# A change to a kernel

A Trainium2 kernel in raw Bass. Each change is traced through the code before it is run; then its result is given, and at the end why.

## The inputs

From the reference program:

~~~python
kernel_name = 'mk_conv_seq_d1_conv_nchw1024_735131'
_drawn_inputs = setup_inputs
def setup_inputs(seed: int = 0):
    np.random.seed(seed)
    _w = jnp.asarray
    def _rec_inputs():
        import jax
        import jax.numpy as jnp
        _gk = jax.random.key(seed)
        x = -0.0003929 + 0.9999 * jax.random.normal(jax.random.fold_in(_gk, 1), (16, 1024, 32, 32), jnp.float32)
        return x
    x = _rec_inputs()
    def _L0_conv_setup():
        import jax, jax.numpy as jnp
        import numpy as np
        import math
        B, CIN, CP, H, W = (16, 1024, 512, 32, 32)
        ORDER = 2
        GAMMA = 0.0001
        EPS = 1e-05
        def _rbf_kernel(t, p, g):
            b, c, h, w = t.shape
            n = c * h * w
            tf = t.reshape(b, n)
            pf = p.reshape(b, n)
            gf = g.reshape(b, n)
            beta = math.exp(-2.0 * GAMMA)
            alphas = [math.sqrt((2.0 * GAMMA) ** o / math.factorial(o) * beta) for o in range(ORDER + 1)]
            t_taylor = jnp.stack([jnp.float32(a) * tf ** o for o, a in enumerate(alphas)], axis=1)
            p_taylor = jnp.stack([jnp.float32(a) * pf ** o for o, a in enumerate(alphas)], axis=1)
            att = jnp.einsum('bkn,bn->bk', p_taylor, gf)
            out = jnp.einsum('bk,bkn->bn', att, t_taylor)
            return out.reshape(b, c, h, w)
        key = jax.random.key(seed)
        k = jax.random.split(key, 5)
        x = jax.random.normal(k[0], (B, CIN, H, W), dtype=jnp.float32)
        s_in = 1.0 / math.sqrt(CIN)
        s_p = 1.0 / math.sqrt(CP)
        Wt = jax.random.normal(k[1], (CP, CIN), dtype=jnp.float32) * s_in
        Wp = jax.random.normal(k[2], (CP, CIN), dtype=jnp.float32) * s_in
        Wg = jax.random.normal(k[3], (CP, CIN), dtype=jnp.float32) * s_in
        Wz = jax.random.normal(k[4], (CIN, CP), dtype=jnp.float32) * s_p
        gn_w = jnp.ones((CIN,), dtype=jnp.float32)
        gn_b = jnp.zeros((CIN,), dtype=jnp.float32)
        return {'x': x, 'Wt': Wt, 'Wp': Wp, 'Wg': Wg, 'Wz': Wz, 'gn_w': gn_w, 'gn_b': gn_b}
    _L0_conv_all = _L0_conv_setup()
    _L0_conv_in = {k: v for k, v in _L0_conv_all.items() if k in ('Wt', 'Wp', 'Wg', 'Wz', 'gn_w', 'gn_b', )}
    del _L0_conv_all
    return {
        "x": x,
        "L0_conv_Wt": _L0_conv_in["Wt"],
        "L0_conv_Wp": _L0_conv_in["Wp"],
        "L0_conv_Wg": _L0_conv_in["Wg"],
        "L0_conv_Wz": _L0_conv_in["Wz"],
        "L0_conv_gn_w": _L0_conv_in["gn_w"],
        "L0_conv_gn_b": _L0_conv_in["gn_b"],
    }
def setup_inputs(seed=0):
    import zlib
    import numpy as np
    out = dict(_drawn_inputs(seed))
    spreads = {'L0_conv_gn_w': (1.0, 0.2), 'L0_conv_gn_b': (0.0, 0.1)}
    factors = {'L0_conv_Wt': 8.0, 'L0_conv_Wp': 8.0}
    for name, (base, spread) in spreads.items():
        noise = np.random.default_rng([zlib.crc32(name.encode()), seed]).standard_normal(out[name].shape)
        drawn = base * np.exp(spread * noise) if base else spread * noise
        out[name] = jnp.asarray(drawn.astype(out[name].dtype))
    for name, factor in factors.items():
        out[name] = (out[name] * factor).astype(out[name].dtype)
    return out
~~~

## The kernel

This version passes the check below. Parts that the changes do not touch are left out, as marked.

~~~python
import math
from contextlib import ExitStack
import concourse.bass as bass
from concourse import mybir
P = 128
NB, CIN, CP, HW = 16, 1024, 512, 1024
EPS = 1e-5
GAMMA = 1e-4
HALF = 512
NH = HW // HALF
KX = CIN // P
KY = CP // P
MZ = CIN // P
PAIRS = KX // 2
SLICES = KX // 2
SET = 4
NFIN = 4
STAGES = 7
KB = KX // 2
R11, R12, R21, R22, RT = range(5)
B_FROM = (R11, RT, R21, R12, R11, RT, R22)
A_ORDER = (0, 5, 1, 2, 6, 3, 4)
# ... lines 23 to 31 stand in the diff
PAIR_AT = {C11: 0, C22: 2, C21: 4, C12: 6}
ALPHA2 = [(2 * GAMMA) ** o / math.factorial(o) * math.exp(-2 * GAMMA) for o in range(3)]
# ... lines 34 to 39 left out
def rbf_nonlocal_block(nc, x, wt_t, wpg_t, wz, wz_t, gn_w, gn_b, out):
    x_v = x.rearrange("b (k p) h w -> b p k (h w)", p=P)
    out_v = out.rearrange("b (m p) h w -> b p m (h w)", p=P)
# ... lines 43 to 47 left out
    with ctx:
        def sb(name, shape, dt=FP32):
            return ctx.enter_context(nc.sbuf_tensor(name, shape, dt))
# ... lines 51 to 62 stand in the diff
        x_lo = sb("x_lo", [P, 4, HALF], FP32R)
        wz_split = sb("wz_split", [P, 4 * STAGES, HALF], FP32R)
        fin_0 = sb("fin_0", [P, 2, HW])
        y_hi = sb("y_hi", [P, 4, HALF], FP32R)
        y_lo = sb("y_lo", [P, 4, HALF], FP32R)
# ... lines 68 to 71 left out
        fin = [buf[:, i, :] for buf in (fin_0, fin_1) for i in range(2)]
        last_fin = [x_raw[:, i, :, :].rearrange("p k n -> p (k n)") for i in range(2)]
        last_fin += [y_raw[:, 2 * i:2 * i + 2, :].rearrange("p k n -> p (k n)") for i in range(2)]
        Y11, Y21 = [y_raw[:, 0:2, :], y_raw[:, 4:6, :]], [y_raw[:, 2:4, :], y_raw[:, 6:8, :]]
        Y12, Y22, YT = (y_raw[:, i:i + 2, :] for i in (8, 10, 12))
# ... lines 77 to 105 left out
        res_landed = [sem(f"res_landed{i}") for i in range(NFIN)]
        last_landed = [sem(f"last_landed{i}") for i in range(NFIN)]
        out_landed = [sem(f"out_landed{i}") for i in range(NFIN)]
        wz_landed = sem("wz_landed")
        gn_landed = sem("gn_landed")
# ... lines 111 to 116 stand in the diff
        b_used = sem("b_used")
        prod_done = sem("prod_done")
# ... lines 119 to 134 left out
        x_lo_ready = sem("x_lo_ready")
# ... lines 136 to 138 left out
        w_ready = sem("w_ready")
        y_hi_ready = sem("y_hi_ready")
        y_lo_ready = sem("y_lo_ready")
        y_summed = sem("y_summed")
        z_done = sem("z_done")
        z1_copied = sem("z1_copied")
        z_read = sem("z_read")
# ... lines 146 to 157 left out
        LAST = NB - 1
        G_STEPS = 8
        @block.sync
        def _(sp):
            def load_b(b):
# ... lines 163 to 166 left out
                sp.dma_start(flat_t[:, 4 * R21:4 * R21 + 4, :], x_v[b, :, KB:KX, 0:HALF]).then_inc(b_landed[R21], 16)
                sp.wait_ge(b_lo_ready, done + 4 * 3 + 4)
                sp.sem_inc(sp_waited, 1)
                sp.dma_start(flat_t[:, 4 * R12:4 * R12 + 4, :], x_v[b, :, 0:KB, HALF:HW]).then_inc(b_landed[R12], 16)
                sp.wait_ge(b_lo_ready, done + 4 * 4 + 4)
                sp.sem_inc(sp_waited, 1)
                sp.dma_start(flat_t[:, 4 * R11:4 * R11 + 4, :], x_v[b, :, 0:KB, 0:HALF]).then_inc(b_landed[R11], 16)
# ... lines 174 to 182 left out
            def load_res(b, n):
                slot = n % NFIN
                if not (isinstance(b, int) and b == 0 and n < NFIN):
                    sp.wait_ge(out_landed[slot], 16 * (b * (MZ // NFIN) + n // NFIN))
                sp.dma_start(fin[slot], x_v[b, :, ROWS[n], :]).then_inc(res_landed[slot], 16)
            for k in range(KB):
                sp.dma_start(a11_raw[:, k, :], wpg_v[:, k, 0, :]).then_inc(a_first[k], 16)
                sp.dma_start(flat_t[:, 4 * R11 + k, :], x_v[0, :, k, 0:HALF]).then_inc(b_first[k], 16)
            for c, sems in ((0, (b12_early, a22_early, b22_early, a21_early)),
                            (2, (b_landed[R12], a22_landed, b_landed[R22], a21_landed))):
                sp.dma_start(flat_t[:, 4 * R12 + c:4 * R12 + c + 2, :],
                             x_v[0, :, c:c + 2, HALF:HW]).then_inc(sems[0], 16)
                sp.dma_start(a22_raw[:, c:c + 2, :], wpg_v[:, KB + c:KB + c + 2, 1, :]).then_inc(sems[1], 16)
                sp.dma_start(flat_t[:, 4 * R22 + c:4 * R22 + c + 2, :],
                             x_v[0, :, KB + c:KB + c + 2, HALF:HW]).then_inc(sems[2], 16)
                sp.dma_start(a21_raw[:, c:c + 2, :], wpg_v[:, c:c + 2, 1, :]).then_inc(sems[3], 16)
            sp.dma_start(a12_raw, wpg_v[:, KB:KX, 0, :]).then_inc(a12_landed, 16)
            sp.dma_start(flat_t[:, 4 * R21:4 * R21 + 4, :], x_v[0, :, KB:KX, 0:HALF]).then_inc(b_landed[R21], 16)
# ... lines 201 to 213 left out
            sp.dma_start(z11_raw, wzt_v[:, 0:KZ, 0:HALF]).then_inc(az_landed[0], 16)
            sp.dma_start(z22_raw, wzt_v[:, KZ:KY, HALF:CIN]).then_inc(az_landed[1], 16)
            sp.dma_start(z21_raw, wzt_v[:, 0:KZ, HALF:CIN]).then_inc(az_landed[2], 16)
            sp.dma_start(z12_raw, wzt_v[:, KZ:KY, 0:HALF]).then_inc(az_landed[3], 16)
            load_x(0, 0, 2)
            load_x(0, 0, 3)
            sp.wait_ge(att_reduced, NB)
# ... lines 221 to 225 left out
            def body(b):
# ... lines 227 to 231 left out
                else:
                    for n in range(NFIN, MZ):
                        load_res(b - 1, n)
                for q in range(1, PAIRS):
                    load_x(b + 1, 1, q)
                for n in range(NFIN):
                    load_res(b, n)
# ... lines 239 to 254 stand in the diff
            for slot in range(NFIN):
                sp.wait_ge(out_landed[slot], 16 * NB * (MZ // NFIN))
        @block.tensor
        def _(pe):
# ... lines 259 to 261 left out
                return nc.tensor.matmul(bank, lo_w, hi_x, start=False, stop=last, skip_group_check=resumed)
            def stage(b, j, odd):
# ... lines 264 to 270 stand in the diff
                        if k == 0 and j == 0 and not (isinstance(b, int) and b == 0):
                            pe.wait_ge(bank_read, READS * (b - 1) + READ_AT[C21] + i + 1)
                        elif k == 0 and j == 1 and not (isinstance(b, int) and b == 0):
                            pe.wait_ge(bank_read, READS * (b - 1) + READ_AT[C12] + i + 1)
                        elif k == 0 and j == 2:
                            pe.wait_ge(p1_copied, SET * b + i + 1)
                        elif k == 0 and j == 3:
                            pe.wait_ge(bank_read, READS * b + READ_AT[P6_SUM] + i + 1)
                        elif k == 0 and j == 4 and i % 2 == 0:
                            pe.wait_ge(pair_summed, 8 * b + PAIR_AT[C11] + i // 2 + 1)
                        elif k == 0 and j == 5:
# ... lines 282 to 289 stand in the diff
                            mm.then_inc(prod_done, 1)
# ... lines 291 to 295 left out
            def t_group(b, h, use):
                half = 2 * b + h
                for k in range(KX):
                    if k % 2 == 0:
                        if isinstance(b, int) and b == 0 and h == 0:
                            pe.wait_ge(w_lo_ready, k // 2 + 1)
                        pe.wait_ge(x_lo_ready, PAIRS * half + k // 2 + 1)
                    for i in range(SET):
                        if k == 0 and isinstance(b, int) and b == 0:
                            pe.wait_ge(bank_read, READS * LAST + READ_AT[(C21, C12)[h]] + i + 1)
                            if h == 1 and i == 0:
                                pe.wait_ge(coef_ready, 1)
# ... lines 308 to 314 stand in the diff
                        if k == KX - 1:
                            mm.then_inc(t_done, 1)
                    if k % 2 == 1 and k < KX - 1:
                        mm.then_inc(x_used, 1)
                    if isinstance(b, int) and b == 0 and h == 0 and k == KX // 2:
                        pe.wait_ge(consts_ready, 1)
                        pe.wait_ge(att_reduced, NB)
                        nc.tensor.matmul(SET_B[0][:, 0:3 * NB], ones[:, :],
                                         att_sum[:, :, :].rearrange("p b j -> p (b j)"),
# ... lines 324 to 348 stand in the diff
                            mm.then_inc(z_done, 1)
            pg_image(0, 0)
            pg_image(1, 1)
            with pe.Fori(1, NB // 2) as c:
                pg_image(2 * c, 0)
                pg_image(2 * c + 1, 1)
            def body(b, odd, last=False):
                t_group(b, 1, banks[1 - odd])
# ... lines 357 to 363 stand in the diff
            body(1, 1)
            with pe.Fori(1, NB // 2 - 1) as c:
                body(2 * c, 0)
                body(2 * c + 1, 1)
            body(LAST - 1, 0)
            body(LAST, 1, last=True)
        @block.scalar
# ... lines 371 to 377 stand in the diff
                    act.wait_ge(b_first[k], 16)
                elif j == 0:
                    act.wait_ge(b_landed[R11], 16 * b)
                elif j in (2, 6):
# ... lines 382 to 395 left out
                nc.scalar.copy(b_hi[:, k, :], flat_t[:, 4 * B_FROM[j] + k, :]).then_inc(b_hi_ready, 1)
# ... lines 397 to 404 stand in the diff
            def copy_g(b, n, odd):
                act.wait_ge(prod_done, SET * (STAGES * b + 2) + 2 * n + 2)
                if isinstance(b, int) and b == 0:
                    act.wait_ge(a_lo_ready, STAGES * KB)
# ... lines 409 to 414 left out
            def pg_image(b, odd, last=False):
                for j in range(STAGES):
                    if isinstance(b, int) and b == 0:
                        if j == 0:
# ... lines 419 to 434 stand in the diff
                        if j == 1:
                            copy_p1(b, k, odd)
                        elif j == 3 and k < 2:
                            copy_g(b, k, odd)
                        if j < STAGES - 1 and not (isinstance(b, int) and b == 0 and j == 0):
# ... lines 440 to 445 left out
            def split_w(s):
                act.wait_ge(w_landed[s], 16)
                act.wait_ge(prod_done, SET * (STAGES * LAST + 2))
                nc.scalar.copy(w_hi[:, s, :], z_sb[:, s, :]).then_inc(w_hi_ready, 1)
            def split_x(b, h, q):
                n = PAIRS * (2 * b + h) + q
                act.wait_ge(x_landed[q % 2], 16 * (PAIRS // 2 * (2 * b + h) + q // 2) + 16)
                if isinstance(n, int) and n < 2:
                    act.wait_ge(prod_done, SET * (STAGES * LAST + 3))
                elif q >= 2:
                    act.wait_ge(x_used, (PAIRS - 1) * (2 * b + h) + q - 1)
                elif q == 0:
                    act.wait_ge(x_used, (PAIRS - 1) * (2 * b + h))
                else:
                    act.wait_ge(t_done, KY * (2 * b + h))
                at = 2 * (q % 2)
                nc.scalar.copy(x_hi[:, at:at + 2, :], x_raw[:, q % 2, :, :]).then_inc(x_hi_ready, 1)
            def t_to_u(b, h, odd):
                for i in range(SET):
                    n = SET * (2 * b + h) + i
                    act.wait_ge(t_done, n + 1)
                    if i == 0:
                        if h == 0 and not (isinstance(b, int) and b < 2):
                            act.wait_ge(z_done, SET * STAGES * (b - 1))
                        elif h == 1 and not (isinstance(b, int) and b == 0):
                            act.wait_ge(z_done, SET * STAGES * b)
# ... lines 472 to 474 left out
                    block_of_w = (Y12, Y22)[i // 2] if h else (Y11, Y21)[i // 2][odd]
                    nc.scalar.activation(block_of_w[:, i % 2, :], banks[(odd, 1 - odd)[h]][i][:, :], ACT.Identity,
                                         bias=coef[:, b, 1:2], scale=coef[:, b, 2:3]).then_inc(u_ready, 1)
# ... lines 478 to 483 stand in the diff
                    elif j == 6:
                        act.wait_ge(w_ready, SET * (2 * b + 2))
# ... lines 486 to 496 stand in the diff
                    act.wait_ge(z_done, SET * STAGES * b + i + 1)
                    if isinstance(b, int) and b == 0:
                        act.wait_ge(az_lo_ready, KZ * STAGES)
                    else:
                        act.wait_ge(fin_scaled, MZ * (b - 1) + i + 1)
# ... lines 502 to 517 stand in the diff
                for k in range(KZ):
# ... lines 519 to 525 stand in the diff
            with act.Fori(1, NB // 2 - 1) as c:
                pg_image(2 * c, 0)
                pg_image(2 * c + 1, 1)
            pg_image(LAST - 1, 0)
            pg_image(LAST, 1, last=True)
# ... lines 531 to 546 left out
            def body(b, odd, last=False):
# ... lines 548 to 558 left out
                if not last:
                    split_x(b + 1, 0, 0)
# ... lines 561 to 568 stand in the diff
                    split_x(b + 1, 0, 2)
                if not first:
                    finish(b - 1, 2, 4)
                if not last:
# ... lines 573 to 579 stand in the diff
                    y_split(b, j, odd)
# ... lines 581 to 595 left out
        def _(dve):
            def a_split(raw, j, chunks=range(KB)):
                for k in chunks:
                    if j in (1, 5):
# ... lines 600 to 607 stand in the diff
                                        op).then_inc(a_summed, 1)
            def b_split(b, j, k):
                dve.wait_ge(b_hi_ready, KB * (STAGES * b + j) + k + 1)
                nc.vector.tensor_tensor(b_lo[:, k, :], flat_t[:, 4 * B_FROM[j] + k, :],
                                        b_hi[:, k, :].bitcast(FP32), ALU.subtract).then_inc(b_lo_ready, 1)
# ... lines 613 to 628 left out
            def evacuate(b, what, k, odd):
                if what == P6_SUM:
                    if k == 0:
                        dve.wait_ge(p1_copied, SET * b + SET)
                        if isinstance(b, int) and b == 0:
                            dve.wait_ge(a_lo_ready, 5 * KB)
# ... lines 635 to 637 left out
                elif what == P67_SUM:
                    if k == 0:
                        if isinstance(b, int) and b == 0:
                            dve.wait_ge(a_lo_ready, 6 * KB)
# ... lines 642 to 651 left out
                elif what in (C22, C21, C12):
                    buf = {C22: sum67, C21: p1_buf, C12: sum6}[what]
# ... lines 654 to 669 left out
            def pg_image(b, odd, last=False):
                for j in range(STAGES):
# ... lines 672 to 696 stand in the diff
                        if j > 0:
                            evacuate(b, j - 1, k, odd)
                        elif not (isinstance(b, int) and b == 0):
                            evacuate(b - 1, C12, k, 1 - odd)
                        if j < STAGES - 1 and not (isinstance(b, int) and b == 0 and j == 0):
# ... lines 702 to 710 left out
            def split_w(s):
                dve.wait_ge(w_hi_ready, s + 1)
                nc.vector.tensor_tensor(w_lo[:, s, :], z_sb[:, s, :], w_hi[:, s, :].bitcast(FP32),
                                        ALU.subtract).then_inc(w_lo_ready, 1)
            def split_x(b, h, q):
                dve.wait_ge(x_hi_ready, PAIRS * (2 * b + h) + q + 1)
                at = 2 * (q % 2)
                nc.vector.tensor_tensor(x_lo[:, at:at + 2, :], x_raw[:, q % 2, :, :],
                                        x_hi[:, at:at + 2, :].bitcast(FP32), ALU.subtract).then_inc(x_lo_ready, 1)
            def u_to_w(b, h, odd):
                for i in range(SET):
                    dve.wait_ge(u_ready, SET * (2 * b + h) + i + 1)
# ... lines 723 to 748 stand in the diff
                bias = 0.0 if j in (1, 3) else z_bias[:, m:m + 1]
                nc.vector.scalar_tensor_tensor(out=dst, in0=bank, scalar=bias, in1=src, op0=ALU.add,
                                               op1=ALU.add).then_inc(z_read, 1)
            def z_stats(b, j, tiles=range(SET)):
# ... lines 753 to 759 stand in the diff
                                       z_sb[:, m, half * HALF:(half + 1) * HALF]).then_inc(z_stat, 1)
            def image_stats(b):
                dve.wait_ge(z_stat, 16 * b + 16)
                if not (isinstance(b, int) and b == 0):
# ... lines 764 to 766 left out
            def bias(b):
                if not (isinstance(b, int) and b == 0):
                    dve.wait_ge(z_read, Z_READS * b)
# ... lines 770 to 783 stand in the diff
                                                   scalar=scale_a[:, m:m + 1], in1=row,
                                                   op0=ALU.mult, op1=ALU.add).then_inc(fin_scaled, 1)
            def az_split(raw, j):
                for k in range(KZ):
                    dve.wait_ge(az_hi_ready, KZ * A_ORDER.index(j) + k + 1)
                    nc.vector.tensor_tensor(wz_split[:, 4 * j + KZ + k, :], raw[:, k, :],
                                            wz_split[:, 4 * j + k, :].bitcast(FP32),
                                            ALU.subtract).then_inc(az_lo_ready, 1)
            def az_sum(dst, in0, in1, op):
# ... lines 793 to 799 stand in the diff
            pg_image(1, 1)
            with dve.Fori(1, NB // 2 - 1) as c:
                pg_image(2 * c, 0)
                pg_image(2 * c + 1, 1)
            pg_image(LAST - 1, 0)
# ... lines 805 to 816 left out
            dve.wait_ge(az_lo_ready, 2 * KZ)
# ... lines 818 to 833 left out
            def body(b, odd, last=False):
# ... lines 835 to 840 left out
                if first:
                    az_split(z12_raw, 2)
                    dve.wait_ge(az_lo_ready, 4 * KZ)
# ... lines 844 to 863 left out
                if not last:
                    split_x(b + 1, 0, 0)
# ... lines 866 to 879 stand in the diff
                    split_x(b + 1, 0, 2)
# ... lines 881 to 901 stand in the diff
                        z_stats(b, (2, 4, 5)[j - 4])
            body(0, 0)
            body(1, 1)
            with dve.Fori(1, NB // 2 - 1) as c:
# ... lines 906 to 915 left out
        def _(pool):
# ... lines 917 to 920 left out
            def channel_factors(b):
# ... lines 922 to 935 left out
                if not (isinstance(b, int) and b == 0):
                    pool.wait_ge(fin_done, MZ * b)
# ... lines 938 to 945 left out
            def b_sums(b):
                for c in range(2):
# ... lines 948 to 952 left out
                    b_sum(R11, R12, R11, c, ALU.subtract)
                    if isinstance(b, int) and c == 0:
                        pool.wait_ge(b22_early, 16)
                    else:
# ... lines 957 to 962 stand in the diff
                for c in range(2):
                    pool.wait_ge(b_landed[R21], 16 * b + 16)
                    pool.wait_ge(b_lo_ready, KB * (STAGES * b + 1) + 2 * c + 2)
                    b_sum(RT, R21, RT, c, ALU.subtract)
            b_sums(0)
            with pool.Fori(1, NB) as b:
# ... lines 969 to 985 stand in the diff
            pool.wait_ge(gn_landed, 32)
            channel_factors(0)
            y_sums(1, 1)
            with pool.Fori(1, NB // 2 - 1) as c:
                channel_factors(2 * c - 1)
                y_sums(2 * c, 0)
                channel_factors(2 * c)
                y_sums(2 * c + 1, 1)
# ... lines 994 to 1000 stand in the diff
    import numpy as _np
# ... lines 1002 to 1022 left out
~~~

## The check

Each version is built for the chip and then run in the instruction-level simulator with its race detector on. The run must end, and the outputs must be finite and agree with the reference within bounds. A version can fail by a data race, a semaphore race, a deadlock, NaN or inf, wrong values, a read of memory that it has not written, or a refusal by the build. The simulator fills memory that was never written with NaN and refuses most reads of bytes that still belong to an earlier tile. The race detector takes semaphore waits and drains, with what follows from them, as order. Queue order serves between TensorE's matmuls and transposes, except in the row-tile case below; on another engine it does not order a compute instruction's write after an earlier compute instruction's read, whatever the distance. It also counts as data races, when nothing orders them, two engines on one PSUM bank and 32-partition quadrant, reads included; two matmuls from different row tiles of one tiling mode into one bank and quadrant; and two Pool instructions in which different Q7 cores both read or both write the same 16 partitions, the cores being counted from each operand's start partition. A wait on an engine's compute instruction covers its earlier compute instructions. Most reads of SBUF or PSUM bytes last written under another tensor's name are refused, padding included.

## Change 1, to the kernel above

~~~diff
--- before.py
+++ after.py
@@ -23,9 +23,12 @@
 OPENS = (0, 1, 4)
 KZ = KY // 2
 Z_OPENS = (0, 1, 2, 4)
-Z_READ_AT = {1: 0, 2: 4, 3: 8, 4: 12, 5: 16, 6: 20}
 Z_READS = 24
 ROWS = (4, 5, 6, 7, 0, 1, 2, 3)
+def z_order(b):
+    return (0, 2, 1, 3, 4, 5, 6) if isinstance(b, int) and b == NB - 1 else tuple(range(STAGES))
+def z_read_at(b, j):
+    return Z_READS * b + 4 * (z_order(b).index(j) - 1)
 P1_COPY, P6_SUM, C11, P67_SUM, C22, C21, C12 = range(7)
 READS = 20
 READ_AT = {P6_SUM: 0, P67_SUM: 4, C22: 8, C21: 12, C12: 16}
@@ -51,12 +54,17 @@
         def sem(name):
             return ctx.enter_context(nc.semaphore(name))
         with ExitStack() as phase1:
-            split_t = phase1.enter_context(nc.sbuf_tensor("split_t", [P, 64, HALF], FP32R))
+            split_a = phase1.enter_context(nc.sbuf_tensor("split_a", [P, 48, HALF], FP32R))
+            with nc.sbuf_tensor("s2_raw", [P, KB, HALF], FP32) as s2_raw:
+                pass
+            split_b = phase1.enter_context(nc.sbuf_tensor("split_b", [P, 16, HALF], FP32R))
             flat_t = phase1.enter_context(nc.sbuf_tensor("flat_t", [P, 36, HALF], FP32))
         sum67, p1_buf, sum6 = flat_t[:, 20:24, :], flat_t[:, 24:28, :], flat_t[:, 28:32, :]
         a21_raw, a11_raw, a12_raw, a22_raw = (flat_t[:, i:i + 4, :] for i in (20, 24, 28, 32))
         tmp_a, tmp_b = flat_t[:, 32:34, :], flat_t[:, 34:36, :]
-        b_hi, b_lo = split_t[:, 56:60, :], split_t[:, 60:64, :]
+        a_parts = [split_a[:, 8 * j:8 * j + 8, :] for j in range(STAGES - 1)] + [split_b[:, 0:8, :]]
+        a_hi, a_lo = [part[:, 0:KB, :] for part in a_parts], [part[:, KB:KX, :] for part in a_parts]
+        b_hi, b_lo = split_b[:, 8:12, :], split_b[:, 12:16, :]
         w_hi = sb("w_hi", [P, SLICES, 2 * CP], FP32R)
         w_lo = sb("w_lo", [P, SLICES, 2 * CP], FP32R)
         x_hi = sb("x_hi", [P, 4, HALF], FP32R)
@@ -111,6 +119,7 @@
         a_hi_ready = sem("a_hi_ready")
         a_lo_ready = sem("a_lo_ready")
         a_summed = sem("a_summed")
+        s3_ready = sem("s3_ready")
         b_hi_ready = sem("b_hi_ready")
         b_lo_ready = sem("b_lo_ready")
         b_summed = sem("b_summed")
@@ -239,16 +248,18 @@
             body(0)
             with sp.Fori(1, LAST) as b:
                 body(b)
-            for n in range(NFIN, MZ):
-                load_res(LAST - 1, n)
-            for n in range(NFIN):
-                load_res(LAST, n)
-            for i, buf in enumerate(last_fin):
-                if i == 0:
-                    sp.wait_ge(x_lo_ready, 2 * PAIRS * NB)
-                if i == 2:
-                    sp.wait_ge(y_lo_ready, KZ * STAGES * LAST)
-                sp.dma_start(buf, x_v[LAST, :, ROWS[NFIN + i], :]).then_inc(last_landed[i], 16)
+            for b in (LAST - 1, LAST):
+                if b == LAST:
+                    for n in range(NFIN):
+                        load_res(b, n)
+                for i, buf in enumerate(last_fin):
+                    if b == LAST - 1 and i == 0:
+                        sp.wait_ge(x_lo_ready, 2 * PAIRS * NB)
+                    elif b == LAST - 1 and i == 2:
+                        sp.wait_ge(y_lo_ready, KZ * STAGES * LAST)
+                    elif b == LAST:
+                        sp.wait_ge(out_landed[i], 16 * LAST * (MZ // NFIN))
+                    sp.dma_start(buf, x_v[b, :, ROWS[NFIN + i], :]).then_inc(last_landed[i], 16)
             for n in range(MZ):
                 sp.wait_ge(fin_done, MZ * LAST + n + 1)
                 sp.dma_start(out_v[LAST, :, ROWS[n], :], (fin + last_fin)[n]).then_inc(out_landed[n % NFIN], 16)
@@ -264,7 +275,9 @@
                 use = banks[(j + odd) % 2]
                 count = STAGES * b + j
                 for k in range(KB):
-                    if isinstance(b, int) and b == 0:
+                    if isinstance(b, int) and b == 0 and j == 1:
+                        pe.wait_ge(a_lo_ready, KB + 2 * (k - k % 2) + 2 + k % 2 + 1)
+                    elif isinstance(b, int) and b == 0:
                         pe.wait_ge(a_lo_ready, KB * A_ORDER.index(j) + k + 1)
                     pe.wait_ge(b_lo_ready, KB * count + k + 1)
                     for i in range(SET):
@@ -282,8 +295,8 @@
                             pe.wait_ge(bank_read, READS * b + READ_AT[P67_SUM] + i + 1)
                         elif k == 0 and j == 6:
                             pe.wait_ge(bank_read, READS * b + READ_AT[C22] + i + 1)
-                        hi_a = split_t[:, 8 * j + k, i * P:(i + 1) * P]
-                        lo_a = split_t[:, 8 * j + KB + k, i * P:(i + 1) * P]
+                        hi_a = a_hi[j][:, k, i * P:(i + 1) * P]
+                        lo_a = a_lo[j][:, k, i * P:(i + 1) * P]
                         mm = three_pass(use[i][:, :], hi_a, lo_a, b_hi[:, k, :], b_lo[:, k, :],
                                         k == 0 and j in OPENS, k == KB - 1, j not in OPENS)
                         if k == KB - 1:
@@ -308,7 +321,7 @@
                         elif k == 0 and h == 0:
                             pe.wait_ge(w_ready, SET * (2 * b - 1) + i + 1)
                         elif k == 0:
-                            pe.wait_ge(z_read, Z_READS * (b - 1) + Z_READ_AT[5] + i + 1)
+                            pe.wait_ge(z_read, z_read_at(b - 1, 5) + i + 1)
                         col = (k % 2) * CP + i * P
                         mm = three_pass(use[i][:, :], w_hi[:, k // 2, col:col + P], w_lo[:, k // 2, col:col + P],
                                         x_hi[:, k % 4, :], x_lo[:, k % 4, :], k == 0, k == KX - 1)
@@ -324,25 +337,26 @@
                                          start=True, stop=True).then_inc(att_done, 1)
             def z_stage(b, j, odd, last):
                 use = banks[(odd + (j in (2, 4, 6))) % 2]
+                at = z_order(b).index(j)
                 for k in range(KZ):
                     if isinstance(b, int) and b == 0:
                         pe.wait_ge(az_lo_ready, KZ * A_ORDER.index(j) + k + 1)
-                    pe.wait_ge(y_lo_ready, KZ * (STAGES * b + j) + k + 1)
+                    pe.wait_ge(y_lo_ready, KZ * (STAGES * b + at) + k + 1)
                     for i in range(SET):
                         if k == 0 and j == 0:
                             if isinstance(b, int) and b == 0:
                                 pe.wait_ge(w_ready, i + 1)
                             else:
-                                pe.wait_ge(z_read, Z_READS * (b - 1) + Z_READ_AT[6] + i + 1)
+                                pe.wait_ge(z_read, z_read_at(b - 1, 6) + i + 1)
                         elif k == 0 and j == 1:
                             pe.wait_ge(z1_copied, SET * b + i + 1)
                         elif k == 0 and j == 2:
                             pe.wait_ge(w_ready, SET * (2 * b + (1 if last else 2)) + i + 1)
                         elif k == 0:
-                            pe.wait_ge(z_read, Z_READS * b + Z_READ_AT[j - 2] + i + 1)
+                            pe.wait_ge(z_read, z_read_at(b, j - 2) + i + 1)
                         hi_a = wz_split[:, 4 * j + k, i * P:(i + 1) * P]
                         lo_a = wz_split[:, 4 * j + KZ + k, i * P:(i + 1) * P]
-                        slot = 2 * ((j + odd) % 2) + k
+                        slot = 2 * ((at + odd) % 2) + k
                         mm = three_pass(use[i][:, :], hi_a, lo_a, y_hi[:, slot, :], y_lo[:, slot, :],
                                         k == 0 and j in Z_OPENS, k == KZ - 1, j not in Z_OPENS)
                         if k == KZ - 1:
@@ -357,7 +371,7 @@
                 z_stage(b, 0, odd, last)
                 if not last:
                     t_group(b + 1, 0, banks[1 - odd])
-                for j in range(1, STAGES):
+                for j in z_order(b)[1:]:
                     z_stage(b, j, odd, last)
             t_group(0, 0, SET_A)
             body(0, 0)
@@ -371,7 +385,7 @@
         def _(act):
             def a_split(raw, j, chunks=range(KB)):
                 for k in chunks:
-                    nc.scalar.copy(split_t[:, 8 * j + k, :], raw[:, k, :]).then_inc(a_hi_ready, 1)
+                    nc.scalar.copy(a_hi[j][:, k, :], raw[:, k, :]).then_inc(a_hi_ready, 1)
             def b_split(b, j, k):
                 count = STAGES * b + j
                 if isinstance(b, int) and b == 0 and j == 0:
@@ -397,8 +411,8 @@
             def copy_p1(b, i, odd):
                 act.wait_ge(prod_done, SET * STAGES * b + i + 1)
                 if isinstance(b, int) and b == 0:
-                    act.wait_ge(a_summed, 8)
-                    act.wait_ge(a_lo_ready, 3 * KB)
+                    act.wait_ge(a_summed, 4)
+                    act.wait_ge(s3_ready, 2)
                 else:
                     act.wait_ge(pair_summed, 8 * (b - 1) + PAIR_AT[C21] + 2)
                 nc.scalar.copy(p1_buf[:, i, :], banks[odd][i][:, :]).then_inc(p1_copied, 1)
@@ -419,16 +433,17 @@
                             for c, landed in ((0, a22_early), (2, a22_landed)):
                                 act.wait_ge(landed, 16)
                                 a_split(a22_raw, 5, (c, c + 1))
-                                act.wait_ge(a_summed, 3 * (c // 2 + 1))
-                                a_split(a11_raw, 1, (c, c + 1))
+                                act.wait_ge(a_summed, c + 2)
+                                a_split(s2_raw, 1, (c, c + 1))
                                 for k in (c, c + 1):
                                     b_split(b, 1, k)
                         elif j == 1:
                             act.wait_ge(a12_landed, 16)
                             a_split(a12_raw, 2)
-                            act.wait_ge(a_summed, 8)
+                        elif j == 2:
+                            act.wait_ge(a_summed, 6)
                             a_split(a12_raw, 6)
-                        elif j == 2:
+                            act.wait_ge(s3_ready, 2)
                             a_split(a21_raw, 3)
                             a_split(a22_raw, 4)
                     for k in range(KB):
@@ -478,6 +493,7 @@
             def y_from(j, odd):
                 return (Y11[odd], YT, Y21[odd], Y12, Y11[odd], YT, Y22)[j]
             def y_split(b, j, odd):
+                at = z_order(b).index(j)
                 for k in range(KZ):
                     if j in (0, 2):
                         act.wait_ge(w_ready, SET * 2 * b + j + k + 1)
@@ -486,11 +502,11 @@
                     else:
                         act.wait_ge(y_summed, 4 * b + {1: 2, 3: 3, 4: 1, 5: 4}[j])
                     if k == 0:
-                        if isinstance(b, int) and STAGES * b + j < 2:
+                        if isinstance(b, int) and STAGES * b + at < 2:
                             act.wait_ge(prod_done, SET * STAGES * NB)
                         else:
-                            act.wait_ge(z_done, SET * (STAGES * b + j - 1))
-                    slot = 2 * ((j + odd) % 2) + k
+                            act.wait_ge(z_done, SET * (STAGES * b + at - 1))
+                    slot = 2 * ((at + odd) % 2) + k
                     nc.scalar.copy(y_hi[:, slot, :], y_from(j, odd)[:, k, :]).then_inc(y_hi_ready, 1)
             def copy_z1(b, odd):
                 for i in range(SET):
@@ -502,16 +518,17 @@
                     nc.scalar.copy(z_sb[:, SET + i, 0:HALF], banks[odd][i][:, :]).then_inc(z1_copied, 1)
             def finish(b, n0, n1):
                 last = isinstance(b, int) and b == LAST
+                late = isinstance(b, int) and b >= LAST - 1
                 for n in range(n0, n1):
                     m = ROWS[n]
-                    row = (fin + last_fin)[n if last else n % NFIN]
+                    row = (fin + last_fin)[n if late else n % NFIN]
                     act.wait_ge(fin_scaled, MZ * b + n + 1)
                     nc.scalar.activation(row, row, ACT.Identity,
                                          bias=shift_b[:, m:m + 1]).then_inc(fin_done, 1)
                     if last:
                         continue
                     act.wait_ge(fin_done, MZ * b + n + 1)
-                    act.dma_start(out_v[b, :, m, :], fin[n % NFIN]).then_inc(out_landed[n % NFIN], 16)
+                    act.dma_start(out_v[b, :, m, :], row).then_inc(out_landed[n % NFIN], 16)
             def az_split(raw, j):
                 if j == 0:
                     act.wait_ge(prod_done, SET * STAGES * NB)
@@ -519,7 +536,7 @@
                     nc.scalar.copy(wz_split[:, 4 * j + k, :], raw[:, k, :]).then_inc(az_hi_ready, 1)
             for k in range(KB):
                 act.wait_ge(a_first[k], 16)
-                nc.scalar.copy(split_t[:, k, :], a11_raw[:, k, :]).then_inc(a_hi_ready, 1)
+                nc.scalar.copy(a_hi[0][:, k, :], a11_raw[:, k, :]).then_inc(a_hi_ready, 1)
                 b_split(0, 0, k)
             pg_image(0, 0)
             pg_image(1, 1)
@@ -561,8 +578,9 @@
                     split_x(b + 1, 0, 1)
                 t_to_u(b, 1, odd)
                 if last:
+                    y_split(b, 2, odd)
+                    copy_z1(b, odd)
                     y_split(b, 1, odd)
-                    copy_z1(b, odd)
                 if not first:
                     finish(b - 1, 0, 2)
                 if not last:
@@ -573,7 +591,7 @@
                     split_x(b + 1, 0, 3)
                     y_split(b, 1, odd)
                     copy_z1(b, odd)
-                y_split(b, 2, odd)
+                    y_split(b, 2, odd)
                 if not last:
                     t_to_u(b + 1, 0, 1 - odd)
                 for j in range(3, STAGES):
@@ -600,8 +618,8 @@
                         dve.wait_ge(a_hi_ready, KB + 2 * (k - k % 2) + 2 * (j == 1) + k % 2 + 1)
                     else:
                         dve.wait_ge(a_hi_ready, KB * A_ORDER.index(j) + k + 1)
-                    nc.vector.tensor_tensor(split_t[:, 8 * j + KB + k, :], raw[:, k, :],
-                                            split_t[:, 8 * j + k, :].bitcast(FP32),
+                    nc.vector.tensor_tensor(a_lo[j][:, k, :], raw[:, k, :],
+                                            a_hi[j][:, k, :].bitcast(FP32),
                                             ALU.subtract).then_inc(a_lo_ready, 1)
             def a_sum(dst, in0, in1, c, op):
                 nc.vector.tensor_tensor(dst[:, c:c + 2, :], in0[:, c:c + 2, :], in1[:, c:c + 2, :],
@@ -672,25 +690,23 @@
                     if isinstance(b, int) and b == 0:
                         if j == 0:
                             for c, landed in ((0, a21_early), (2, a21_landed)):
-                                n = 3 * (c // 2)
                                 a_split(a22_raw, 5, (c, c + 1))
                                 dve.wait_ge(landed, 16)
                                 dve.wait_ge(a_lo_ready, KB + 2 * c + 2)
                                 a_sum(a22_raw, a21_raw, a22_raw, c, ALU.add)
-                                dve.wait_ge(a_summed, n + 1)
-                                a_sum(a21_raw, a11_raw, a21_raw, c, ALU.subtract)
-                                dve.wait_ge(a_summed, n + 2)
-                                a_sum(a11_raw, a22_raw, a11_raw, c, ALU.subtract)
-                                a_split(a11_raw, 1, (c, c + 1))
+                                dve.wait_ge(a_summed, c + 1)
+                                a_sum(s2_raw, a22_raw, a11_raw, c, ALU.subtract)
+                                a_split(s2_raw, 1, (c, c + 1))
                                 for k in (c, c + 1):
                                     b_split(b, 1, k)
                         elif j == 1:
-                            a_split(a12_raw, 2)
+                            for c in (0, 2):
+                                a_split(a12_raw, 2, (c, c + 1))
+                        elif j == 2:
                             dve.wait_ge(a_lo_ready, 4 * KB)
                             for c in (0, 2):
-                                a_sum(a12_raw, a12_raw, a11_raw, c, ALU.subtract)
+                                a_sum(a12_raw, a12_raw, s2_raw, c, ALU.subtract)
                             a_split(a12_raw, 6)
-                        elif j == 2:
                             a_split(a21_raw, 3)
                             a_split(a22_raw, 4)
                     for k in range(KB):
@@ -723,26 +739,28 @@
                     w = ((Y12, Y22)[i // 2] if h else (Y11, Y21)[i // 2][odd])[:, i % 2, :]
                     nc.vector.tensor_tensor(w, banks[(odd, 1 - odd)[h]][i][:, :], w, ALU.mult).then_inc(w_ready, 1)
             def y_split(b, j, k, odd):
-                dve.wait_ge(y_hi_ready, KZ * (STAGES * b + j) + k + 1)
-                slot = 2 * ((j + odd) % 2) + k
+                at = z_order(b).index(j)
+                dve.wait_ge(y_hi_ready, KZ * (STAGES * b + at) + k + 1)
+                slot = 2 * ((at + odd) % 2) + k
                 raw = (Y11[odd], YT, Y21[odd], Y12, Y11[odd], YT, Y22)[j]
                 nc.vector.tensor_tensor(y_lo[:, slot, :], raw[:, k, :], y_hi[:, slot, :].bitcast(FP32),
                                         ALU.subtract).then_inc(y_lo_ready, 1)
             def read_z(b, j, i, odd):
-                dve.wait_ge(z_done, SET * (STAGES * b + j) + i + 1)
+                at = z_order(b).index(j)
+                dve.wait_ge(z_done, SET * (STAGES * b + at) + i + 1)
                 bank = banks[(odd + (j in (2, 4, 6))) % 2][i][:, :]
                 p1 = z_sb[:, SET + i, 0:HALF]
                 dst = {1: z_sb[:, i, HALF:HW], 2: z_sb[:, i, 0:HALF], 3: z_sb[:, SET + i, HALF:HW],
                        4: z_sb[:, SET + i, HALF:HW], 5: p1, 6: z_sb[:, i, HALF:HW]}[j]
                 src = p1 if j in (1, 2, 3, 5) else dst
-                if j == 1 and not (isinstance(b, int) and b == 0):
+                if at == 1 and not (isinstance(b, int) and b == 0):
                     dve.wait_ge(fin_scaled, MZ * (b - 1) + SET + i + 1)
-                elif j == 2 and i == 0:
+                if j == 2 and i == 0:
                     dve.wait_ge(z_bias_ready, b + 1)
                 elif j == 4:
-                    dve.wait_ge(z_read, Z_READS * b + Z_READ_AT[3] + i + 1)
+                    dve.wait_ge(z_read, z_read_at(b, 3) + i + 1)
                 elif j == 6:
-                    dve.wait_ge(z_read, Z_READS * b + Z_READ_AT[1] + i + 1)
+                    dve.wait_ge(z_read, z_read_at(b, 1) + i + 1)
                 if j in (1, 2, 3):
                     dve.wait_ge(z1_copied, SET * b + i + 1)
                 m = i if j in (2, 6) else SET + i
@@ -753,7 +771,7 @@
                 half = 0 if j in (2, 5) else 1
                 for i in tiles:
                     m = i if j in (2, 6) else SET + i
-                    dve.wait_ge(z_read, Z_READS * b + Z_READ_AT[j] + i + 1)
+                    dve.wait_ge(z_read, z_read_at(b, j) + i + 1)
                     if j == 2 and i == 0 and not (isinstance(b, int) and b == 0):
                         dve.wait_ge(mv_ready, b)
                     nc.vector.bn_stats(stats[:, 8 * half + m, :],
@@ -770,14 +788,16 @@
                 nc.vector.tensor_scalar(z_bias[:, :], wz_rowsum[:, :], coef[:, b, 0:1], None,
                                         ALU.mult).then_inc(z_bias_ready, 1)
             def scale(b, n0, n1):
-                last = isinstance(b, int) and b == LAST
+                late = isinstance(b, int) and b >= LAST - 1
                 for n in range(n0, n1):
                     m = ROWS[n]
-                    row = (fin + last_fin)[n if last else n % NFIN]
+                    row = (fin + last_fin)[n if late else n % NFIN]
                     if n == n0:
                         dve.wait_ge(ab_ready, b + 1)
-                    if last and n >= NFIN:
-                        dve.wait_ge(last_landed[n - NFIN], 16)
+                    if late and n >= NFIN:
+                        dve.wait_ge(last_landed[n - NFIN], 16 * (b - LAST + 2))
+                    elif isinstance(b, int) and b == LAST:
+                        dve.wait_ge(res_landed[n], 16 * b * (MZ // NFIN))
                     else:
                         dve.wait_ge(res_landed[n % NFIN], 16 * (b * (MZ // NFIN) + n // NFIN) + 16)
                     nc.vector.scalar_tensor_tensor(out=row, in0=z_sb[:, m, :],
@@ -793,7 +813,7 @@
                 nc.vector.tensor_tensor(dst, in0, in1, op).then_inc(az_summed, 1)
             for k in range(KB):
                 dve.wait_ge(a_hi_ready, k + 1)
-                nc.vector.tensor_tensor(split_t[:, KB + k, :], a11_raw[:, k, :], split_t[:, k, :].bitcast(FP32),
+                nc.vector.tensor_tensor(a_lo[0][:, k, :], a11_raw[:, k, :], a_hi[0][:, k, :].bitcast(FP32),
                                         ALU.subtract).then_inc(a_lo_ready, 1)
                 b_split(0, 0, k)
             pg_image(0, 0)
@@ -866,14 +886,8 @@
                     split_x(b + 1, 0, 1)
                 u_to_w(b, 1, odd)
                 if last:
-                    dve.wait_ge(w_ready, SET * (2 * b + 1) + 2)
-                    dve.wait_ge(y_lo_ready, KZ * STAGES * b + KZ)
-                    nc.vector.tensor_tensor(Y11[odd], Y12, Y11[odd], ALU.subtract).then_inc(y_summed, 1)
-                    dve.wait_ge(w_ready, SET * (2 * b + 2))
-                    dve.wait_ge(y_summed, 4 * b + 1)
-                    nc.vector.tensor_tensor(YT, Y22, Y11[odd], ALU.subtract).then_inc(y_summed, 1)
                     for k in range(KZ):
-                        y_split(b, 1, k, odd)
+                        y_split(b, 2, k, odd)
                 if not first:
                     scale(b - 1, 0, 4)
                 if not last:
@@ -881,21 +895,25 @@
                     split_x(b + 1, 0, 3)
                     for k in range(KZ):
                         y_split(b, 1, k, odd)
-                for k in range(KZ):
-                    y_split(b, 2, k, odd)
+                    for k in range(KZ):
+                        y_split(b, 2, k, odd)
+                else:
+                    for k in range(KZ):
+                        y_split(b, 1, k, odd)
                 if not first:
                     scale(b - 1, 4, MZ)
                 if not last:
                     u_to_w(b + 1, 0, 1 - odd)
                 for j in range(2, STAGES):
-                    read_z(b, j - 1, 0, odd)
+                    read = z_order(b)[j - 1]
+                    read_z(b, read, 0, odd)
                     for k in range(KZ):
                         if j < STAGES - 1:
                             y_split(b, j + 1, k, odd)
                         elif not last:
                             y_split(b + 1, 0, k, 1 - odd)
-                        read_z(b, j - 1, k + 1, odd)
-                    read_z(b, j - 1, 3, odd)
+                        read_z(b, read, k + 1, odd)
+                    read_z(b, read, 3, odd)
                     if not last and j in (4, 5):
                         split_x(b + 1, 1, j - 4)
                     if last and j > 3:
@@ -957,6 +975,11 @@
                         pool.wait_ge(b_landed[R22], 16 * b + 16)
                     pool.wait_ge(b_summed, 8 * b + 2 * c + 1)
                     b_sum(RT, R22, R11, c, ALU.subtract)
+                if isinstance(b, int):
+                    for c in (0, 2):
+                        pool.wait_ge(a_summed, c + 1)
+                        nc.gpsimd.tensor_tensor(a21_raw[:, c:c + 2, :], a11_raw[:, c:c + 2, :],
+                                                a21_raw[:, c:c + 2, :], ALU.subtract).then_inc(s3_ready, 1)
                 for c in range(2):
                     pool.wait_ge(b_summed, 8 * b + 4)
                     b_sum(R12, R22, R12, c, ALU.subtract)
@@ -969,17 +992,16 @@
                 b_sums(b)
             def y_sum(dst, in0, in1):
                 nc.gpsimd.tensor_tensor(dst, in0, in1, ALU.subtract).then_inc(y_summed, 1)
-            def y_sums(b, odd, last=False):
-                if not last:
-                    pool.wait_ge(w_ready, SET * (2 * b + 1) + 2)
-                    pool.wait_ge(y_lo_ready, KZ * STAGES * b + KZ)
-                    y_sum(Y11[odd], Y12, Y11[odd])
-                    pool.wait_ge(w_ready, SET * (2 * b + 2))
-                    pool.wait_ge(y_summed, 4 * b + 1)
-                    y_sum(YT, Y22, Y11[odd])
+            def y_sums(b, odd):
+                pool.wait_ge(w_ready, SET * (2 * b + 1) + 2)
+                pool.wait_ge(y_lo_ready, KZ * STAGES * b + KZ)
+                y_sum(Y11[odd], Y12, Y11[odd])
+                pool.wait_ge(w_ready, SET * (2 * b + 2))
+                pool.wait_ge(y_summed, 4 * b + 1)
+                y_sum(YT, Y22, Y11[odd])
                 pool.wait_ge(y_summed, 4 * b + 2)
                 y_sum(Y12, Y22, Y12)
-                pool.wait_ge(y_lo_ready, KZ * (STAGES * b + 2))
+                pool.wait_ge(y_lo_ready, KZ * (STAGES * b + z_order(b).index(1) + 1))
                 y_sum(YT, Y21[odd], YT)
             y_sums(0, 0)
             pool.wait_ge(consts_ready, 1)
@@ -994,7 +1016,7 @@
             channel_factors(LAST - 2)
             y_sums(LAST - 1, 0)
             channel_factors(LAST - 1)
-            y_sums(LAST, 1, last=True)
+            y_sums(LAST, 1)
             channel_factors(LAST)
 _OUT_SHAPE = (NB, CIN, 32, 32)
 def kernel(x, L0_conv_Wt, L0_conv_Wp, L0_conv_Wg, L0_conv_Wz, L0_conv_gn_w, L0_conv_gn_b):
~~~

### Trace

1. Hunks in order.
- Constants: `Z_READ_AT` becomes `z_order`/`z_read_at`; only image 15 swaps stages 1 and 2.
- SBUF: `split_t` (64 rows) becomes `split_a` (48) and `split_b` (16), with `s2_raw` (4 rows, 8 KiB) opened and closed between them. `a_hi`, `a_lo`, `b_hi`, `b_lo` are remade.
- New semaphore `s3_ready`.
- SP tail: image 14's rows of n=4 to 7 also go through `last_fin`.
- PE: new `a_lo_ready` value for stage 1, operand views, z waits and slots by position `at`.
- ACT: splits from `s2_raw`, `copy_p1` waits, stage 2 split placement, `y_split`/`copy_z1` order, `finish` rows.
- DVE: `a_sum` chain, `read_z`, `z_stats`, `scale`, image 15's sums removed.
- Pool: the subtraction into `a21_raw`, and `y_sums` complete for image 15.

2. Space and addresses. 48 + 16 = 64 rows, so the phase total is unchanged. For j=6, old rows 48:56 are now `split_b[:, 0:8]`; `b_hi` at 56:60 is `split_b` 8:12. With scoped allocation `s2_raw` takes rows 48:52, the bytes of `a_hi[6]`. Does anything read these bytes under the wrong name? `s2_raw` is written by DVE and read by ACT (`a_split(s2_raw, 1)`), DVE (the same split) and `a_sum(a12_raw, a12_raw, s2_raw)`. `a_hi[6]` is written later by ACT and read by PE.

3. Is that ACT overwrite ordered? `a_summed` runs 1,2 (c=0), 3,4 (c=2), 5,6 (a12 sums). ACT waits for 6. DVE's last `s2_raw` reads carry 5 and 6. ACT's own earlier reads raised `a_hi_ready`, which DVE's `a_split(s2_raw, 1)` waited for before those sums. Both readers are covered.

4. The first sums. DVE splits a22 rows 0,1 (`a_hi_ready` 5,6), waits `a_lo_ready` 6, adds a21 into a22, waits `a_summed` 1, then writes `s2_raw`. ACT waits `c + 2` = 2 and raises `a_hi_ready` to 7,8. For c=2: `a_lo_ready` 10, sums 3 and 4, ACT waits 4. DVE's read of its own `s2_raw` follows through `a_hi_ready`.

5. Pool's `a21_raw` write. It waits `a_summed` 1, then 3, meaning DVE finished reading that half of a21, and the DVE wait on `a21_early`/`a21_landed` carries the DMA. a11 had landed because DVE waited for ACT's four first copies. Result a11 - a21 matches the old formula. Operands are fp32 SBUF starting at partition 0, legal on Pool, with no core mismatch.

6. `p1_buf` is rows 24:28, the same as `a11_raw`. Can `copy_p1` overwrite too early? a11 readers are ACT's first copies, DVE's first splits and the sums numbered 2 and 4, and Pool's two subtractions. `act.wait_ge(a_summed, 4)` and `act.wait_ge(s3_ready, 2)` close all of them; S2 no longer lives there, so the dropped `a_lo_ready` wait loses nothing.

7. Later overlays: `sum6` = `a12_raw`, and P6_SUM waits `a_lo_ready` 20, after stage 6's split. `sum67` = `a21_raw`, and P67_SUM waits 24, after stage 3's split, which itself follows ACT's `s3_ready` wait. The `a_lo_ready` order is 4 (j0), 5,6 (j5), 7,8 (j1), 9,10 (j5), 11,12 (j1), 16, 20, 24, 28. PE stage 1 waits 7, 8, 11, 12: exact.

8. Could the start deadlock? Pool reaches `s3_ready` after four `b_sum` calls whose printed waits need loads and `b_summed`; DVE's c=2 sums need only the first half of stage 1's b data. ACT's stage 1 then waits for 4 sums and Pool. No printed wait points backwards. Lines 948 to 952 are left out.

9. Image 15, odd=1, order 0,2,1,3,4,5,6. PE banks: 0 on `banks[1]`, 2 on `banks[0]`, 1 on `banks[1]`, 3 on `banks[1]`. Stage 2 waits `w_ready` 125 to 128, the reads of `t_group(15, 1)` from `banks[0]`. Stage 1 waits `z1_copied`. Stage 3 waits `z_read` 360+4+i+1 (read of 1), stage 4 waits 360+i+1 (read of 2), stage 5 368+i+1, stage 6 372+i+1. DVE reads `z_order(b)[j - 1]`: 2,1,3,4,5, so the counts agree. Stages 3, 5 and 6 accumulate on the same banks as before.

10. y slots. At position 1 ACT waits `z_done` 420, at position 2 424: in each case the position two earlier is finished. ACT writes 0,2,1,3 and DVE follows 0,2,1,3. PE indexes the same `at`. Pool's final YT write waits `y_lo_ready` 2*(105+3)=216, after stage 1's split of YT; the old 214 would have been too early, and `z_order(b).index(1) + 1` supplies the difference.

11. Removed DVE sums. Pool issues them with the waits 126, 212, 128 and `y_summed` 61. 212 also covers image 14's YT reads. Pool runs `channel_factors(14)` first; DVE's stage 1 split comes after `scale(14, 0, 4)`, which already requires that result, so no new cycle. ACT's `copy_z1` needs `fin_scaled` 113 to 116, from a `scale` that follows only stage 2's split.

12. `read_z` for j=2 at position 1 waits `fin_scaled` 112+4+i+1, freeing row i, since `if at == 1` is now separate from `if j == 2`. Stage 1 writes row i afterwards. Stage 6 waits `z_read_at(15, 1)`, stage 4 `z_read_at(15, 3)`. `z_stats` of 2,4,5 run after their reads. The call of `bias(b)` is not printed, but the whole DVE tail from `u_to_w` on is, so it precedes these reads.

13. Image 14 in `last_fin`. x_raw: SP waits `x_lo_ready` 128, all splits done. `y_raw` rows 0:4 are `Y11[0]`, `Y21[0]`; image 15 uses rows 4:8 and 8:14. `y_lo_ready` 210 covers image 14's splits, and through its stage 5, Pool's last read of `Y21[0]`. DVE waits `last_landed` 16. Is this load reachable before `scale(14, 4, MZ)`? All x splits feed `t_group(15, 1)`, whose result `u_to_w` has consumed earlier, so yes.

14. Reload for image 15: `out_landed` 480 on each slot means 30 stores landed, image 14's rows n and n+4 included; the ACT store now uses `row`. `last_landed` then reaches 32, matching `16 * (b - LAST + 2)`. `res_landed`: 14 + 15 + 1 = 30 loads, 480 = `16 * b * 2`. Image 14 waits 464. The final wait of 512 equals 32 stores.

15. Weighing. No printed step leaves a fault. The riskiest access is ACT's write of `a_hi[6]` over `s2_raw`, closed by `act.wait_ge(a_summed, 6)`; next is the reuse of `y_raw[:, 0:4]` while image 15 runs, closed by the `y_lo_ready` wait at 210. The residual risk is in left-out lines. The forecast is a pass.

Verdict before the run: it passes the check (chance of passing: 86 in 100).

### Result

The version passed the check.

## Why change 1 passed

A near version deadlocked:

~~~text
DeadlockException: Deadlock detected!
simulate(): machine quiescent with 21 timeline(s) still parked — deadlock:
  core 0 I-10106: parked on SemWait { wait: SyncWait { sync_type: semaphore, id: 129, ant_name: Some("res_landed0"), wait_mode: sem_ge_imm, wait_value: Some(496), wait_reg: None }, receive_overhead_ns: 7 }
  core 0 I-10564: parked on SemWait { wait: SyncWait { sync_type: semaphore, id: 97, ant_name: Some("barrier_Pool_Activation_PE_DVE_SP_release"), wait_mode: sem_ge_imm, wait_value: Some(1), wait_reg: None }, receive_overhead_ns: 12 }
[cut]
~~~

From that version to this one:

~~~diff
--- before.py
+++ after.py
@@ -797,4 +797,6 @@
                     if late and n >= NFIN:
                         dve.wait_ge(last_landed[n - NFIN], 16 * (b - LAST + 2))
+                    elif isinstance(b, int) and b == LAST:
+                        dve.wait_ge(res_landed[n], 16 * b * (MZ // NFIN))
                     else:
                         dve.wait_ge(res_landed[n % NFIN], 16 * (b * (MZ // NFIN) + n // NFIN) + 16)
~~~

The easiest break was the count of `res_landed`. The SP tail now sends image 14's rows of n=4 to 7 through `last_fin`, raising `last_landed` instead. Slot 0 gets `load_res` for images 0 to 14 with n=0 (15) and images 0 to 13 with n=4 (14). The tail adds `load_res(b, n)` for image 15, giving 30 loads, so `res_landed[0]` ends at 480.

The general wait, `16 * (b * (MZ // NFIN) + n // NFIN) + 16`, asks 464 at image 14 and n=0, which 29 loads meet. At image 15 it asks 16 * 30 + 16 = 496, counting a load that no longer exists. The added branch `dve.wait_ge(res_landed[n], 16 * b * (MZ // NFIN))` asks 480, exactly the total.

The near version lacked that branch. Its message names `res_landed0` with value 496; the printed wait that forms this value is in `scale`, so I-10106 is likely that DVE wait for image 15. The barrier entry is a follower. The rule comes from the code's counts and the message: a wait above the last value a semaphore reaches never ends.

The reused rows are sound too: `last_landed` reaches 32 against `16 * (b - LAST + 2)`, and each reload waits for `out_landed` 480, image 14's stores included.

The trace in hindsight. The forecast was right. Step 14 decided it: 14 + 15 + 1 = 30 loads give 480, the value the near version missed by asking 496. Step 13 closed the other half, the early reuse of `x_raw` and `y_raw` at 128 and 210. Step 8 left open the Pool lines before `s3_ready`, and step 12 inferred the place of the `bias(b)` call; both rested on left-out lines. The pass settles that neither stops or spoils the simulated run. It settles nothing about the chip, which is not run.

To carry over. When a change moves some loads to another buffer and semaphore, recount the final total of the old semaphore and compare it with every later wait on it, above all the waits of the last iteration, whose formula may still count the moved loads.
